# A change to a kernel

A Trainium2 kernel in raw Bass. Each change is traced through the code before it is run; then its result is given, and at the end why.

## The inputs

From the reference program:

~~~python
kernel_name = 'mk_adj_preln_d4_adj_r2_c59c73'
~~~

The reference program's inputs, by name, type and shape:

~~~text
x: float32 [64, 128, 128]
adj: int32 [64, 128, 128]
nodemask: float32 [64, 128]
L0_gnn_W: float32 [128, 128]
L0_gnn_b: float32 [128]
L0_gnn_a: float32 [256]
L1_gnn_W1: float32 [128, 128]
L1_gnn_b1: float32 [128]
L1_gnn_W2: float32 [128, 128]
L1_gnn_b2: float32 [128]
L1_gnn_Wu: float32 [128, 256]
L1_gnn_bu: float32 [128]
L2_gnn_W: float32 [128, 128]
L2_gnn_a_w: float32 [8, 256]
L2_gnn_a_b: float32 [8]
L3_gnn_W1: float32 [64, 128]
L3_gnn_b1: float32 [64]
L3_gnn_g1: float32 [64]
L3_gnn_be1: float32 [64]
L3_gnn_W2: float32 [1, 64]
L3_gnn_b2: float32 [1]
L3_gnn_Wg: float32 [128, 128]
L3_gnn_bg: float32 [128]
L3_gnn_gg: float32 [128]
L3_gnn_beg: float32 [128]
L3_gnn_Wt: float32 [128, 256]
L3_gnn_bt: float32 [128]
~~~

## The kernel

This version passes the check below. Parts that the changes do not touch are left out, as marked.

~~~python
from contextlib import ExitStack
import numpy as np
import concourse.bass as bass
from concourse import mybir
ALU = mybir.AluOpType
ACT = mybir.ActivationFunctionType
F32 = mybir.dt.float32
BF16 = mybir.dt.bfloat16
I32 = mybir.dt.int32
AX = mybir.AxisListType
B, N, C = 64, 128, 128
G = 4
QUADS = B // G
QC = G * N
EPS = 1e-5
# ... lines 16 to 25 stand in the diff
MAXED = (0, 2)
def done(n):
    return n + 1 + BIAS
def constants():
    bf = mybir.dt.np(BF16)
# ... lines 31 to 37 stand in the diff
    dmask = np.ones((N, HID), np.float32)
    dmask[N // 2:, HID - 1] = 0.0
    quarter, row = np.divmod(np.arange(N), 32)
    linrows = np.where(np.isin(row, (0, 2)), np.where(quarter < 2, 0.01, 1.0), 0.0).astype(np.float32).reshape(N, 1)
    slab, half, step, node = np.meshgrid(MAXED, range(2), range(8), range(N), indexing="ij")
    other = (node + 1 + 8 * slab + 32 * half + step) % N
    ends = (np.arange(N)[:, None] == node.reshape(1, -1)) * 1.0 + (np.arange(N)[:, None] == other.reshape(1, -1))
    return {
        "c_linrows": linrows,
        "c_ends": ends.astype(bf),
        "c_ident": np.eye(N, dtype=np.float32),
# ... lines 49 to 55 stand in the diff
class Parts:
    pass
def build(nc, a, out):
    with ExitStack() as ctx:
        k = Parts()
        k.a = a
        k.sb = lambda c, name, shape, dt: c.enter_context(nc.sbuf_tensor(name, shape, dt))
        k.ps = lambda c, name, shape, dt=F32: c.enter_context(nc.psum_tensor(name, shape, dt))
        k.sem = lambda name: ctx.enter_context(nc.semaphore(name))
        sb = lambda name, shape, dt=F32: k.sb(ctx, name, shape, dt)
        k.x = sb("x_all", [N, B * C])
        k.negm = sb("negm", [N, B * N], BF16)
        k.ident = sb("ident", [N, N])
# ... lines 69 to 73 left out
        k.centered, k.normed = k.sem("centered"), k.sem("normed")
        k.norm_sems = [k.sem(f"norm_{n}") for n in ("halves", "parts", "eps_added", "rooted")]
# ... lines 76 to 83 left out
        k.b2 = sb("l1_b2", [C, 1])
        k.wuT = sb("l1_wuT", [C, 2, C])
        k.bu = sb("l1_bu_bc", [N, C])
# ... lines 87 to 101 left out
def phase_load(nc, k, a):
    with ExitStack() as ctx:
# ... lines 104 to 113 left out
        loaded, turned, copied, folded, spread = (k.sem(n) for n in (
# ... lines 115 to 118 left out
        masked = k.sem("masked")
        x_in = [k.sem(f"x_in{i}") for i in range(DEPTH)]
        adj_in = [k.sem(f"adj_in{i}") for i in range(DEPTH)]
        turns = [
            (a["L0_gnn_W"], N, w0T[:, :]), (a["L1_gnn_W1"], N, k.w1T[:, :]), (a["L1_gnn_W2"], N, k.w2T[:, :]),
            (a["L1_gnn_Wu"][:, 0:C], N, k.wuT[:, 0, :]), (a["L1_gnn_Wu"][:, C:2 * C], N, k.wuT[:, 1, :]),
# ... lines 125 to 130 left out
        row = lambda v, n: v.rearrange("(o c) -> o c", o=1).broadcast_to([n, v.shape[0]])
        with nc.Block() as block:
            @block.sync
            def _(sp):
# ... lines 135 to 137 left out
                load(k.ident[:, :], a["c_ident"])
                load(k.identb[:, :], a["c_identb"])
                for i, (src, rows, _) in enumerate(turns):
                    load(raw[0:rows, i, :], src)
# ... lines 142 to 149 left out
                load(k.b2[:, :], col(a["L1_gnn_b2"], C))
                load(k.ab[:, :], col(a["L2_gnn_a_b"], HEADS))
                load(k.b0[:, :], row(a["L0_gnn_b"], N))
                load(k.bu[:, :], row(a["L1_gnn_bu"], N))
                load(k.bt[:, :], row(a["L3_gnn_bt"], N))
                for half in (0, HID):
                    rows = slice(half, half + HID)
                    load(k.pcol[rows, 0:1], col(a["L3_gnn_b1"], HID))
                    load(k.pcol[rows, 1:2], col(a["L3_gnn_g1"], HID))
# ... lines 159 to 176 left out
            def _(pe):
# ... lines 178 to 184 left out
                nc.tensor.transpose(ps[:, 3, N:N + B], nmraw[:, :], k.ident[0:B, 0:B]).then_inc(turned, 1)
# ... lines 186 to 190 left out
            def _(dve):
# ... lines 192 to 198 left out
                EARLY = QUADS - 4
# ... lines 200 to 215 left out
                nc.vector.tensor_reduce(k.c0[:, :], ps[:, 6, 0:2], AX.X, ALU.add).then_inc(spread, 1)
# ... lines 217 to 224 left out
def phase_norm(nc, k, layer):
    with ExitStack() as ctx:
        sb = lambda name: k.sb(ctx, f"n{layer}_{name}", [N, B], F32)
# ... lines 228 to 230 left out
        with nc.Block() as block:
            @block.vector
            def _(dve):
                mean = (k.stats[:, :, 1], k.stats[:, :, 4])
                summed = (k.stats[:, :, 2], k.stats[:, :, 5])
                nc.vector.tensor_tensor(msum[:, :], mean[0], mean[1], ALU.add)
                nc.vector.tensor_tensor(mdif[:, :], mean[0], mean[1], ALU.subtract)
                nc.vector.tensor_tensor(squares[:, :], summed[0], summed[1], ALU.add).then_inc(halves, 1)
# ... lines 239 to 243 left out
                nc.vector.scalar_tensor_tensor(out=ve[:, :], in0=apart[:, :], scalar=0.25, in1=within[:, :],
                                               op0=ALU.mult, op1=ALU.add).then_inc(eps_added, 1)
# ... lines 246 to 257 left out
def normalize(nc, k, pool, xn, layer, g):
    nc.gpsimd.tensor_tensor(quad_rows(xn), quad_rows(k.x[:, bass.ds(g * QC, QC)]), per_row(k.nmean, g),
                            ALU.add).then_inc(k.centered, 1)
    pool.wait_ge(k.centered, normalized(layer, g))
    nc.gpsimd.tensor_tensor(quad_rows(xn), quad_rows(xn), per_row(k.rstd, g), ALU.mult).then_inc(k.normed, 1)
def phase_gat(nc, k):
    phase_norm(nc, k, 0)
    with ExitStack() as ctx:
        sb = lambda name, shape, dt=F32: k.sb(ctx, "g_" + name, shape, dt)
        xn = sb("xn", [N, 2, QC])
        hT = sb("hT", [C, 2, QC])
# ... lines 269 to 277 left out
        sem = lambda name: k.sem("g_" + name)
        transposed, relued, h_mm, h_ready, e_mm, e_copied, leaky, negmax, expd = (sem(n) for n in (
            "transposed", "relued", "h_mm", "h_ready", "e_mm", "e_copied", "leaky", "negmax", "expd"))
        ex_turned, exT_ready, recip, scaled, out_mm, added = (sem(n) for n in (
# ... lines 282 to 293 left out
        with nc.Block() as block:
# ... lines 295 to 305 left out
            def _(pe):
                for s in (transposed, h_mm, e_mm, ex_turned, out_mm):
                    pe.sem_inc(s, BIAS)
                def turn(g, p):
                    pe.wait_ge(k.normed, normalized(0, g))
                    pe.wait_ge(relued, done(g - 1))
                    for i in range(G):
                        last = nc.tensor.transpose(psT[:, b(i)], xn[:, p, b(i)], k.ident[:, :])
                    last.then_inc(transposed, 1)
                def slot(g, p, exists):
                    q = 1 - p
                    if exists(4):
# ... lines 318 to 320 left out
                        pe.wait_ge(added, done(m - 1))
# ... lines 322 to 325 left out
                    if exists(3):
# ... lines 327 to 329 left out
                        for i in range(G):
                            last = nc.tensor.transpose(psD[:, b(i)], ex[:, q, b(i)], k.ident[:, :])
                        last.then_inc(ex_turned, 1)
                    if exists(0):
                        pe.wait_ge(relued, done(g))
                        pe.wait_ge(h_ready, done(g - 1))
                        for i in range(G):
                            last = nc.tensor.matmul(psH[:, b(i)], hT[:, p, b(i)], k.w0[:, :], start=True, stop=True)
                        last.then_inc(h_mm, 1)
                        pe.wait_ge(e_copied, done(g - 1))
                        nc.tensor.matmul(psE[:, :], k.wdst[:, :], hT[:, p, :], start=True, stop=False)
                        nc.tensor.matmul(psE[:, :], k.identb[:, :], k.negm[:, bass.ds(g * QC, QC)], start=False, stop=False)
                        for i in range(G):
                            last = nc.tensor.matmul(psE[:, b(i)], hT[:, p, b(i)], k.wsrc[:, :], start=False, stop=i == G - 1)
                        last.then_inc(e_mm, 1)
                    if exists(-1):
                        turn(g + 1, q)
                turn(0, 0)
                slots(pe, slot)
            @block.scalar
            def _(act):
                for s in (relued, e_copied, expd):
                    act.sem_inc(s, BIAS)
                def relu(g, p):
                    act.wait_ge(transposed, done(g))
                    act.wait_ge(e_mm, done(g - 2))
                    nc.scalar.activation(hT[:, p, :], psT[:, :], ACT.Relu).then_inc(relued, 1)
                def slot(g, p, exists):
                    if exists(2):
# ... lines 359 to 362 left out
                        for i in range(G):
                            last = nc.scalar.activation(ex[:, p, b(i)], el[:, p, b(i)], ACT.Exp, bias=nmx[:, p, i:i + 1],
                                                        accum_out=zs[:, p, i:i + 1])
                        last.then_inc(expd, 1)
                    if exists(0):
                        act.wait_ge(e_mm, done(g))
                        act.wait_ge(expd, done(g - 2))
                        nc.scalar.activation(el[:, p, :], psE[:, :], ACT.Identity, bias=k.c0[:, 0:1]).then_inc(e_copied, 1)
                    if exists(-1):
                        relu(g + 1, 1 - p)
                relu(0, 0)
                slots(act, slot)
            @block.vector
            def _(dve):
                for s in (h_ready, leaky, negmax, exT_ready, recip, scaled, added):
                    dve.sem_inc(s, BIAS)
                def slot(g, p, exists):
                    q = 1 - p
                    if exists(3):
# ... lines 382 to 386 left out
                        dve.wait_ge(added, done(m - 2))
                        nc.vector.tensor_tensor(rzm[:, q, :], rz[:, q, :], k.nmT[:, bass.ds(m * G, G)], ALU.mult).then_inc(scaled, 1)
                    if exists(1):
# ... lines 390 to 395 left out
                        nc.vector.tensor_reduce(nmx[:, q, :], el[:, q, :].rearrange("n (b c) -> n b c", c=N), AX.X, ALU.max,
                                                negate=True).then_inc(negmax, 1)
                    if exists(4):
# ... lines 399 to 401 left out
                        for i in range(G):
                            xs = k.x[:, bass.ds((m * G + i) * C, C)]
                            last = nc.vector.scalar_tensor_tensor(out=xs, in0=psO[:, b(i)], scalar=rzm[:, p, i:i + 1], in1=xs,
                                                                  op0=ALU.mult, op1=ALU.add)
                        last.then_inc(added, 1)
# ... lines 407 to 411 left out
                    if exists(4):
                        m = g - 4
                        dve.wait_ge(added, done(m))
                        ln_stats(nc, k, m)
                    if exists(0):
                        dve.wait_ge(h_mm, done(g))
                        nc.vector.tensor_tensor(
                            hs[:, bass.ds(g * QC, QC)].rearrange("n (b c) -> n b c", c=C),
                            psH[:, :].rearrange("n (b c) -> n b c", c=C),
                            k.b0[:, :].unsqueeze(1).broadcast_to([N, G, C]), ALU.add).then_inc(h_ready, 1)
                slots(dve, slot)
def phase_maxpass(nc, k):
# ... lines 424 to 443 stand in the diff
        consts, padded, transposed, relued, m2_mm, m2_copied, m1_mm, m1_copied = (sem(n) for n in (
# ... lines 445 to 454 stand in the diff
                for u in (0, 1):
                    quad(2 * t + (u + 1), 1 - u, True, True)
            quad(QUADS - 1, 1, True, False)
        with nc.Block() as block:
            @block.sync
            def _(sp):
                sp.dma_start(sel[:, :], k.a["c_sel"]).then_inc(consts, 16)
                sp.dma_start(nhot[:, :], k.a["c_nhot"]).then_inc(consts, 16)
                sp.wait_ge(consts, 32)
            @block.gpsimd
            def _(pool):
                def step(g, p):
                    pool.wait_ge(transposed, done(g - 2))
                    normalize(nc, k, pool, xn[:, p, :], 1, g)
                with pool.Fori(0, QUADS // 2) as t:
                    for u in (0, 1):
                        step(2 * t + u, u)
            @block.tensor
            def _(pe):
# ... lines 474 to 479 stand in the diff
                    for i in range(G):
                        last = nc.tensor.transpose(psF[:, b(i)], xn[:, p, b(i)], k.ident[:, :])
                    last.then_inc(transposed, 1)
                def second(g, p):
                    pe.wait_ge(relued, done(g))
                    nc.tensor.matmul(psF[:, :], k.w2T[:, :], hT[:, p, :], start=True, stop=True).then_inc(m2_mm, 1)
                def first(g, p):
                    pe.wait_ge(m2_copied, done(g))
# ... lines 488 to 503 stand in the diff
                def select(g, i, r):
                    n = (g * G + i) * NG + r
# ... lines 506 to 523 stand in the diff
                    for at in range(ITEMS):
                        if at + 1 < ITEMS:
                            prepare(g, *divmod(at + 1, NG))
# ... lines 527 to 539 stand in the diff
                first(0, 0)
                prepare(0, 0, 0)
                quads(pe, quad)
                update(QUADS - 1, 1)
            @block.scalar
            def _(act):
                for s in (relued, m2_copied, m1_copied, tT_ready, onehot_ready, mT_ready):
                    act.sem_inc(s, BIAS)
                act.wait_ge(consts, 32)
                def relu(g, p):
                    act.wait_ge(transposed, done(g))
                    act.wait_ge(u_mm, done(g - 2))
                    nc.scalar.activation(hT[:, p, :], psF[:, :], ACT.Relu).then_inc(relued, 1)
# ... lines 553 to 568 stand in the diff
                    nc.scalar.activation(flat(tableT), psTT[:, 0:w], ACT.Copy).then_inc(tT_ready, 1)
                    act.wait_ge(match_mm, done(n))
                    nc.scalar.activation(flat(onehot), psC[:, 0:w], ACT.Relu, bias=nhot[:, 0:1]).then_inc(onehot_ready, 1)
# ... lines 572 to 588 stand in the diff
                first(0, 0)
                quads(act, quad)
# ... lines 591 to 671 stand in the diff
                statistics(QUADS - 1)
def phase_heads(nc, k):
    phase_norm(nc, k, 2)
    with ExitStack() as ctx:
        sb = lambda name, shape, dt=F32: k.sb(ctx, "a_" + name, shape, dt)
        HC = HEADS * N
        ROWS = 3 * HEADS
        KR = ROWS + 3
        S2 = 32
        SR = S2 + HEADS
        xn = sb("xn", [N, 2, QC])
        hT = sb("hT", [C, QC])
# ... lines 684 to 697 left out
        bounced = k.sem("a_bounced")
        psF, psA, psO = (k.ps(ctx, "a_" + n, [N, QC]) for n in ("psF", "psA", "psO"))
        psE = k.ps(ctx, "a_psE", [N, 2, HC])
        sem = lambda name: k.sem("a_" + name)
        grounded, consts, cleared, transposed, relued, h_mm, h_ready, s_mm, s_split = (sem(n) for n in (
            "grounded", "consts", "cleared", "transposed", "relued", "h_mm", "h_ready", "s_mm", "s_split"))
        placed, e_mm, e_copied, leaky, negmax, expd = (sem(n) for n in (
            "placed", "e_mm", "e_copied", "leaky", "negmax", "expd"))
        recip, scaled, att_mm, att_ready, out_mm, added = (sem(n) for n in (
            "recip", "scaled", "att_mm", "att_ready", "out_mm", "added"))
# ... lines 708 to 720 left out
        with nc.Block() as block:
            @block.sync
            def _(sp):
# ... lines 724 to 727 left out
                for g in range(QUADS):
                    p = g % 2
                    sp.wait_ge(s_split, done(4 * g + 3))
                    for half, first in ((0, 0), (1, S2)):
                        sp.dma_start(bounce[p, half].rearrange("t h c -> h t c"), parts[first:first + HEADS, p, :, :]).then_inc(bounced, 16)
# ... lines 733 to 747 left out
            def _(pe):
# ... lines 749 to 752 left out
                def turn(g, p):
                    pe.wait_ge(k.normed, normalized(2, g))
                    pe.wait_ge(h_ready, done(g - 1))
                    for i in range(G):
                        last = nc.tensor.transpose(psF[:, b(i)], xn[:, p, b(i)], k.ident[:, :])
                    last.then_inc(transposed, 1)
                def node_scores(g):
                    pe.wait_ge(relued, done(g))
                    nc.tensor.matmul(psF[0:SR, :], wa[:, :], hT[:, :], start=True, stop=True).then_inc(s_mm, 1)
                def hidden(g):
                    pe.wait_ge(s_split, done(4 * g + 1))
                    for i in range(G):
                        last = nc.tensor.matmul(psF[:, b(i)], hT[:, b(i)], k.wl2[:, :], start=True, stop=True)
                    last.then_inc(h_mm, 1)
                def slot(g, p, i, behind, ahead):
                    n = g * G + i
                    if behind(0):
                        pe.wait_ge(placed, 32 * g + 32)
                        pe.wait_ge(leaky, done(n - 2))
                        for half in (0, 1):
                            at = psE[:, i % 2, half * 512:(half + 1) * 512]
# ... lines 774 to 779 left out
                    if behind(4):
                        pe.wait_ge(att_ready, done(n - 4))
                        if i == 0:
                            pe.wait_ge(added, done(g - 2))
# ... lines 784 to 803 left out
            def _(act):
                for s in (relued, h_ready, e_copied, expd):
                    act.sem_inc(s, BIAS)
                def relu(g):
                    act.wait_ge(transposed, done(g))
                    act.wait_ge(h_mm, done(g - 1))
                    nc.scalar.activation(hT[:, :], psF[:, :], ACT.Relu).then_inc(relued, 1)
                def hidden(g, p):
                    act.wait_ge(h_mm, done(g))
                    act.wait_ge(out_mm, done(G * g - (G + 1)))
                    nc.scalar.activation(hs[:, p, :], psF[:, :], ACT.Copy).then_inc(h_ready, 1)
                def slot(g, p, i, behind, ahead):
                    n = g * G + i
                    if behind(2):
# ... lines 818 to 821 left out
                        for h in range(HEADS):
                            last = nc.scalar.activation(ex[:, i % 2, b(h)], eu[:, i % 2, b(h)], ACT.Exp,
                                                        bias=nmx[:, i % 2, h:h + 1], accum_out=zs[:, i % 2, h:h + 1])
                        last.then_inc(expd, 1)
                    if behind(0):
                        act.wait_ge(e_mm, done(n))
                        act.wait_ge(expd, done(n - 2))
                        nc.scalar.activation(eu[:, i % 2, :], psE[:, i % 2, :], ACT.Relu, scale=0.99).then_inc(e_copied, 1)
# ... lines 830 to 837 left out
            def _(dve):
# ... lines 839 to 848 left out
                def split_scores(g, p, placed_before=True):
# ... lines 850 to 852 left out
                    nc.vector.tensor_scalar(parts[:, p, 0, :], psF[0:SR, :], ab[:, 0:1], None, ALU.add).then_inc(s_split, 1)
                    dve.wait_ge(s_split, done(4 * g))
                    nc.vector.scalar_tensor_tensor(out=rest[:, :], in0=psF[0:SR, :], scalar=ab[:, 0:1], in1=parts[:, p, 0, :],
                                                   op0=ALU.add, op1=ALU.subtract).then_inc(s_split, 1)
# ... lines 857 to 860 left out
                def finish(g):
                    dve.wait_ge(out_mm, done(g * G + (G - 1)))
                    xs = k.x[:, bass.ds(g * QC, QC)]
                    nc.vector.tensor_tensor(xs, psO[:, :], xs, ALU.add).then_inc(added, 1)
                    dve.wait_ge(added, done(g))
                    ln_stats(nc, k, g)
                def slot(g, p, i, behind, ahead):
# ... lines 868 to 883 left out
                    if behind(1):
                        m = n - 1
                        dve.wait_ge(e_copied, done(m))
                        nc.vector.scalar_tensor_tensor(out=eu[:, odd, :], in0=psE[:, odd, :], scalar=0.01, in1=eu[:, odd, :],
                                                       op0=ALU.mult, op1=ALU.add).then_inc(leaky, 1)
# ... lines 889 to 898 left out
DUP = N + HID
# ... lines 900 to 924 left out
def phase_pair_inputs(nc, k, hd, split, ends, p1T2):
    with ExitStack() as ctx:
        xn = k.sb(ctx, "i_xn", [N, 2, QC], F32)
        hT = k.sb(ctx, "i_hT", [C, 2, QC], F32)
        rest = k.sb(ctx, "i_rest", [N, 2, G * HID], F32)
        psT, psY = k.ps(ctx, "i_psT", [N, QC]), k.ps(ctx, "i_psY", [N, 2, QC])
        sem = lambda name: k.sem("i_" + name)
        consts, transposed, relued, copied, y_mm, high_ready, rest_ready, mid_ready, low_ready = (sem(n) for n in (
            "consts", "transposed", "relued", "copied", "y_mm", "high_ready", "rest_ready", "mid_ready", "low_ready"))
        b = lambda i: slice(i * N, (i + 1) * N)
        part = lambda g, t: split[:, bass.ds(g * (G * 3 * HID), G * 3 * HID)].rearrange("n (b t o) -> n b t o", b=G, t=3)[:, :, t, :]
        rows = lambda v: v.rearrange("n (b o) -> n b o", o=HID)
# ... lines 937 to 940 left out
        with nc.Block() as block:
# ... lines 942 to 969 left out
            def _(act):
                for s in (relued, high_ready):
                    act.sem_inc(s, BIAS)
                def step(g, p):
# ... lines 974 to 976 left out
                    nc.scalar.activation(hT[:, p, :], psT[:, :], ACT.Relu).then_inc(relued, 1)
                    act.wait_ge(y_mm, done(g))
                    nc.scalar.activation(part(g, 0), rows(psY[:, p, 0:G * HID]), ACT.Copy, scale=-1.0).then_inc(high_ready, 1)
                quads(act, step)
            @block.vector
            def _(dve):
# ... lines 983 to 985 left out
                def step(g, p):
# ... lines 987 to 996 left out
                    nc.vector.tensor_copy(part(g, 1), rows(rest[:, p, :])).then_inc(mid_ready, 1)
                    dve.wait_ge(mid_ready, done(g))
                    nc.vector.tensor_tensor(part(g, 2), rows(rest[:, p, :]), part(g, 1), ALU.subtract).then_inc(low_ready, 1)
                quads(dve, step)
def windows(hd, n, s):
    one = hd[:, bass.ds(n * DUP, N)]
    far = hd[:, bass.ds(n * DUP + (1 + DS * s), N)]
    part = list(one.ap)[0]
    return (bass.AP(one.tensor, one.offset, [part, [0, 2], [0, DS], [1, N]]),
            bass.AP(far.tensor, far.offset, [part, [HID // 2, 2], [1, DS], [1, N]]))
def phase_pair_hidden(nc, k, hd, split, ends, p1T2, hidden, alpha, beta, diag0):
    with ExitStack() as ctx:
        sb = lambda name, shape, dt=F32: k.sb(ctx, "v_" + name, shape, dt)
# ... lines 1010 to 1022 left out
        psS = k.ps(ctx, "v_psS", [N, 512])
        sem = lambda name: k.sem("v_" + name)
        cleared, consts, sub_done, vabs_done, aabs_done, max_done, w_mm, evacuated, squared, totals, folded, algebra, rooted, own_mm = (sem(n) for n in (
            "cleared", "consts", "sub_done", "vabs_done", "aabs_done", "max_done", "w_mm", "evacuated", "squared", "totals", "folded", "algebra", "rooted", "own_mm"))
        weighed = sem("weighed")
        stored = [sem(f"stored{s}") for s in range(SLABS)]
# ... lines 1029 to 1035 left out
        with nc.Block() as block:
# ... lines 1037 to 1055 left out
            def _(dve):
# ... lines 1057 to 1061 left out
                def step(n, buf0):
                    def larger(s):
                        one, far = windows(hd, n, s)
                        dve.wait_ge(w_mm, done((n - 1) * SLABS + s))
                        nc.vector.tensor_tensor(slab(s), one, far, ALU.max).then_inc(max_done, 1)
                    def subtract(s):
                        one, far = windows(hd, n, s)
                        dve.wait_ge(w_mm, done((n - 1) * SLABS + s))
                        nc.vector.tensor_tensor(slab(s), one, far, ALU.subtract).then_inc(sub_done, 1)
# ... lines 1071 to 1080 left out
                nc.vector.tensor_reduce(tot[:, 1:2], hsq[:, :], AX.X, ALU.add).then_inc(totals, 1)
# ... lines 1082 to 1087 left out
                b1, g1, be1, w2, b2 = (k.pcol[:, i:i + 1] for i in range(5))
# ... lines 1089 to 1131 left out
            def _(pe):
# ... lines 1133 to 1167 left out
                nc.tensor.matmul(psS[:, 4:5], spread[0:HID, :], ones[0:HID, 0:1], start=True, stop=True).then_inc(own_mm, 1)
def phase_pair_scores(nc, k, hd, hy, hidden, alpha, beta, diag0, scratch, ystats):
    with ExitStack() as ctx:
        sb = lambda name, shape, dt=F32: k.sb(ctx, "s_" + name, shape, dt)
# ... lines 1172 to 1180 left out
        rows = sb("rows", [N, 512])
# ... lines 1182 to 1194 left out
        sem = lambda name: k.sem("s_" + name)
        consts, cleared, set_up, unfolded, prefilled, arelu_done, vrelu_done, affine_done, leaky_done, p0_mm, p1_mm = (sem(n) for n in (
            "consts", "cleared", "set_up", "unfolded", "prefilled", "arelu_done", "vrelu_done", "affine_done", "leaky_done", "p0_mm", "p1_mm"))
        rows_ready, turned, rot_ready, fwd_ready, m_mm, negmax, expd = (sem(n) for n in (
            "rows_ready", "turned", "rot_ready", "fwd_ready", "m_mm", "negmax", "expd"))
        recip, dg_ready, att_mm, att_ready, hg_mm, hg_ready, y_mm, y_ready, counted = (sem(n) for n in (
            "recip", "dg_ready", "att_mm", "att_ready", "hg_mm", "hg_ready", "y_mm", "y_ready", "counted"))
        hx_ready = sem("hx_ready")
        loaded = [sem(f"loaded{i}") for i in range(4)]
        written = [sem("written0"), sem("written1")]
        back = [sem("back0"), sem("back1")]
# ... lines 1206 to 1217 left out
        with nc.Block() as block:
# ... lines 1219 to 1259 left out
            def _(dve):
# ... lines 1261 to 1278 left out
                nc.vector.scalar_tensor_tensor(out=rowbias[:, :], in0=psA[:, 1:2], scalar=linrows[:, 0:1], in1=k.pcol[:, 4:5],
                                               op0=ALU.mult, op1=ALU.add).then_inc(set_up, 1)
# ... lines 1281 to 1285 left out
                def step(n, p, t, zero, one, two, three, four, five, six, seven):
# ... lines 1287 to 1301 left out
                    if six:
# ... lines 1303 to 1308 left out
                        nc.vector.tensor_scalar(dg[:, p, :], k.ident[:, :], rz[:, p:p + 1], None, ALU.mult).then_inc(dg_ready, 1)
                    if five:
# ... lines 1311 to 1313 left out
                        nc.vector.tensor_reduce(nmx[:, q:q + 1], psM[:, 0:N], AX.X, ALU.max, negate=True).then_inc(negmax, 1)
# ... lines 1315 to 1327 left out
                    if four:
# ... lines 1329 to 1331 left out
                        nc.vector.tensor_tensor(fwd[:, p, :], wide[:, p, 0:N], wide[:, p, N:2 * N], ALU.add).then_inc(fwd_ready, 1)
                graphs(dve, step)
            @block.scalar
            def _(act):
# ... lines 1336 to 1342 left out
                def step(n, p, t, zero, one, two, three, four, five, six, seven):
# ... lines 1344 to 1349 left out
                    if one:
# ... lines 1351 to 1353 left out
                        nc.scalar.activation(rows[:, :], psR[:, q, :], ACT.Identity, bias=rowbias[:, 0:1]).then_inc(rows_ready, 1)
# ... lines 1355 to 1357 left out
                    if seven:
                        m = n - 7
                        act.wait_ge(y_mm, done(m))
                        nc.scalar.activation(hy[:, bass.ds(m * C, C)], psA[:, 128:256], ACT.Identity,
                                             bias=k.pcol[:, 5:6]).then_inc(y_ready, 1)
# ... lines 1363 to 1376 left out
            def _(pe):
# ... lines 1378 to 1393 left out
                def second(m, p):
                    pe.wait_ge(leaky_done, done(2 * m + 1))
                    for q in range(4):
                        last = nc.tensor.matmul(psR[32 * q:32 * q + 32, p, :], place[:, 1, :],
                                                hid[:, 2 + q // 2, (q % 2) * 512:(q % 2) * 512 + 512], start=False, stop=True)
                    last.then_inc(p1_mm, 1)
# ... lines 1400 to 1435 left out
def phase_output(nc, k, hd, hy, ystats, out):
    with ExitStack() as ctx:
        sb = lambda name, shape, dt=F32: k.sb(ctx, "o_" + name, shape, dt)
# ... lines 1439 to 1444 left out
        psU = k.ps(ctx, "o_psU", [N, 2, 512])
        sem = lambda name: k.sem("o_" + name)
        algebra, rooted, scaled, leaky, h_copied, u_mm, biased, res_ready = (sem(n) for n in (
            "algebra", "rooted", "scaled", "leaky", "h_copied", "u_mm", "biased", "res_ready"))
        stored = [sem("stored0"), sem("stored1")]
# ... lines 1450 to 1454 left out
        with nc.Block() as block:
            @block.vector
            def _(dve):
# ... lines 1458 to 1473 left out
                def relu(g, p):
                    dve.wait_ge(scaled, done(g))
                    nc.vector.scalar_tensor_tensor(out=yn[:, p, :], in0=yn[:, p, :], scalar=0.01, in1=yn[:, p, :],
                                                   op0=ALU.mult, op1=ALU.max).then_inc(leaky, 1)
                def step(g, p, t, next=True):
                    if next:
                        relu(g + 1, 1 - p)
                    dve.wait_ge(u_mm, done(g))
                    dve.wait_ge(res_ready, done(g - 2))
                    nc.vector.tensor_tensor(
                        t1[:, p, :].rearrange("n (b c) -> n b c", c=C), psU[:, p, :].rearrange("n (b c) -> n b c", c=C),
                        k.bt[:, :].unsqueeze(1).broadcast_to([N, G, C]), ALU.add).then_inc(biased, 1)
                    dve.wait_ge(biased, done(g))
                    dve.wait_ge(stored[p], 16 * t + 16)
                    nc.vector.tensor_tensor(res[:, p, :], t1[:, p, :], k.x[:, bass.ds(g * QC, QC)], ALU.add).then_inc(res_ready, 1)
# ... lines 1489 to 1495 left out
            def _(pool):
                pool.sem_inc(h_copied, BIAS)
                def step(g, p, t):
                    pool.wait_ge(u_mm, done(g - 2))
# ... lines 1500 to 1504 left out
            def _(act):
# ... lines 1506 to 1509 left out
                def step(g, p, t):
                    act.wait_ge(u_mm, done(g - 2))
# ... lines 1512 to 1515 left out
            def _(pe):
                pe.sem_inc(u_mm, BIAS)
                def step(g, p, t):
                    pe.wait_ge(h_copied, done(g))
                    pe.wait_ge(leaky, done(g))
                    pe.wait_ge(biased, done(g - 2))
# ... lines 1522 to 1524 left out
                    last.then_inc(u_mm, 1)
# ... lines 1526 to 1555 left out
~~~

## The check

Each version is built for the chip and then run in the instruction-level simulator with its race detector on. The run must end, and the outputs must be finite and agree with the reference within bounds. A version can fail by a data race, a semaphore race, a deadlock, NaN or inf, wrong values, a read of memory that it has not written, or a refusal by the build. The simulator fills memory that was never written with NaN and refuses most reads of bytes that still belong to an earlier tile. The race detector takes semaphore waits and drains, with what follows from them, as order. Queue order serves between TensorE's matmuls and transposes, except in the row-tile case below; on another engine it does not order a compute instruction's write after an earlier compute instruction's read, whatever the distance. It also counts as data races, when nothing orders them, two engines on one PSUM bank and 32-partition quadrant, reads included; two matmuls from different row tiles of one tiling mode into one bank and quadrant; and two Pool instructions in which different Q7 cores both read or both write the same 16 partitions, the cores being counted from each operand's start partition. A wait on an engine's compute instruction covers its earlier compute instructions. Most reads of SBUF or PSUM bytes last written under another tensor's name are refused, padding included.

## Change 1, to the kernel above

~~~diff
--- before.py
+++ after.py
@@ -16,10 +16,10 @@
 BIG = float(2.0 ** 60)
 LOWEST = -3.0e38
 HEADS = 8
-BLK = 6
-NBLK = (N + BLK - 1) // BLK
+BLK = 5
+NBLK = 28
 SUB = 2 ** BLK
-NCH = NBLK // 2
+NCH = NBLK // 4
 NG = (NCH + 3) // 4
 HID = C // 2
 BIAS = 12
@@ -31,7 +31,7 @@
     subset = np.arange(SUB)
     sel = np.zeros((N, NBLK * SUB), np.float32)
     for j in range(N):
-        blk, t = divmod(j, BLK)
+        t, blk = divmod(j, NBLK)
         sel[j, blk * SUB:(blk + 1) * SUB] = 2.0 * ((subset >> t) & 1) - 1.0
     nhot = 1.0 - sum((subset >> t) & 1 for t in range(BLK))
     blockind = np.tile(np.repeat(np.eye(HEADS), QC, axis=1), (3, 1))
@@ -49,7 +49,7 @@
         "c_identb": np.eye(N, dtype=np.float32).astype(bf),
         "c_sel": sel.astype(bf),
         "c_blockind": blockind.astype(bf),
-        "c_nhot": np.tile(nhot, 2).astype(np.float32).reshape(N, 1),
+        "c_nhot": np.tile(nhot, 4).astype(np.float32).reshape(N, 1),
         "c_dmask": dmask,
         "c_fold": np.tile(np.eye(HID, dtype=np.float32), (2, 2)),
     }
@@ -424,20 +424,20 @@
     phase_norm(nc, k, 1)
     with ExitStack() as ctx:
         sb = lambda name, shape, dt=F32: k.sb(ctx, "m_" + name, shape, dt)
-        PADN = NBLK * BLK
         xn = sb("xn", [N, 2, QC])
         hT = sb("hT", [C, 2, QC])
         m1 = sb("m1", [C, 2, QC])
-        m2 = sb("m2", [C, 2, G, PADN])
+        m2 = sb("m2", [C, 2, QC])
         table = sb("table", [C, G, NBLK, SUB])
         tableT = sb("tableT", [N, 2, 4, C])
         onehot = sb("onehot", [N, 2, 4, N])
-        part = sb("part", [C, G, NG, N])
+        part = sb("part", [C, 2, NG, N])
         mx = sb("mx", [C, QC])
+        both = sb("both", [C, QC])
         mT = sb("mT", [C, 2, QC])
-        upd = sb("upd", [N, QC])
         sel = sb("sel", [N, NCH * 128], BF16)
         nhot = sb("nhot", [N, 1])
+        one = sb("one", [1, N])
         psF, psTT, psC, psU = (k.ps(ctx, "m_" + n, [N, QC]) for n in ("psF", "psTT", "psC", "psU"))
         psS = k.ps(ctx, "m_psS", [N, 4, 512])
         sem = lambda name: k.sem("m_" + name)
@@ -445,10 +445,11 @@
             "consts", "padded", "transposed", "relued", "m2_mm", "m2_copied", "m1_mm", "m1_copied"))
         grown, tabled, t_turned, tT_ready, match_mm, onehot_ready = (sem(n) for n in (
             "grown", "tabled", "t_turned", "tT_ready", "match_mm", "onehot_ready"))
-        selected, reduced, merged, summed, mT_ready, u_mm, biased, added = (sem(n) for n in (
-            "selected", "reduced", "merged", "summed", "mT_ready", "u_mm", "biased", "added"))
+        selected, reduced, merged, summed, mT_ready, u_mm, added = (sem(n) for n in (
+            "selected", "reduced", "merged", "summed", "mT_ready", "u_mm", "added"))
         b = lambda i: slice(i * N, (i + 1) * N)
         ITEMS = G * NG
+        chunks = lambda r: range(4 * r, min(4 * r + 4, NCH))
         def quads(eng, quad):
             quad(0, 0, False, True)
             with eng.Fori(0, QUADS // 2 - 1) as t:
@@ -474,6 +475,7 @@
                 for s in (transposed, m2_mm, m1_mm, t_turned, match_mm, selected, u_mm):
                     pe.sem_inc(s, BIAS)
                 pe.wait_ge(consts, 32)
+                pe.wait_ge(padded, 1)
                 def turn(g, p):
                     pe.wait_ge(k.normed, normalized(1, g))
                     pe.wait_ge(m1_copied, done(g - 1))
@@ -488,16 +490,15 @@
                     nc.tensor.matmul(psF[:, :], k.w1T[:, :], hT[:, p, :], start=True, stop=True).then_inc(m1_mm, 1)
                 def prepare(g, i, r):
                     n = (g * G + i) * NG + r
-                    chunks = range(4 * r, min(4 * r + 4, NCH))
                     if r == 0:
                         pe.wait_ge(tabled, done(g * G + i))
                     pe.wait_ge(tT_ready, done(n - 1))
-                    for c in chunks:
+                    for c in chunks(r):
                         last = nc.tensor.transpose(psTT[:, b(c % 4)],
-                                                   table[:, i, 2 * c:2 * c + 2, :].rearrange("z q s -> z (q s)"), k.ident[:, :])
+                                                   table[:, i, 4 * c:4 * c + 4, :].rearrange("z q s -> z (q s)"), k.ident[:, :])
                     last.then_inc(t_turned, 1)
                     pe.wait_ge(onehot_ready, done(n - 1))
-                    for c in chunks:
+                    for c in chunks(r):
                         last = nc.tensor.matmul(psC[:, b(c % 4)], sel[:, c * 128:(c + 1) * 128],
                                                 k.mask1[:, bass.ds((g * G + i) * N, N)], start=True, stop=True)
                     last.then_inc(match_mm, 1)
@@ -506,18 +507,20 @@
                     par = (i * NG + r) % 2
                     pe.wait_ge(tT_ready, done(n))
                     pe.wait_ge(onehot_ready, done(n))
-                    pe.wait_ge(reduced, done(n - 2))
-                    for c in range(4 * r, min(4 * r + 4, NCH)):
-                        for q in (0, 1):
+                    pe.wait_ge(reduced, done(n - 1))
+                    for c in chunks(r):
+                        for q in range(4):
                             rows = slice(SUB * q, SUB * q + SUB)
-                            last = nc.tensor.matmul(psS[:, 2 * par + q, b(c % 4)], tableT[rows, par, c % 4, :],
+                            last = nc.tensor.matmul(psS[:, q, b(c % 4)], tableT[rows, par, c % 4, :],
                                                     onehot[rows, par, c % 4, :], start=True, stop=True)
                     last.then_inc(selected, 1)
                 def update(g, p):
+                    pe.wait_ge(added, done(g - 1))
+                    nc.tensor.matmul(psU[:, :].rearrange("n (b c) -> n b c", c=C), one[:, :],
+                                     k.bu[0:1, :].unsqueeze(1).broadcast_to([1, G, C]), start=True, stop=False)
                     pe.wait_ge(mT_ready, done(g))
-                    pe.wait_ge(biased, done(g - 1))
                     for i in range(G):
-                        nc.tensor.matmul(psU[:, b(i)], hT[:, p, b(i)], k.wuT[:, 0, :], start=True, stop=False)
+                        nc.tensor.matmul(psU[:, b(i)], hT[:, p, b(i)], k.wuT[:, 0, :], start=False, stop=False)
                         last = nc.tensor.matmul(psU[:, b(i)], mT[:, p, b(i)], k.wuT[:, 1, :], start=False, stop=True)
                     last.then_inc(u_mm, 1)
                 def quad(g, p, prev, next):
@@ -527,13 +530,13 @@
                         elif next:
                             prepare(g + 1, 0, 0)
                         select(g, *divmod(at, NG))
-                        if at == NG - 1 and prev:
+                        if at == 0 and next:
+                            turn(g + 1, 1 - p)
+                        if at == 1 and next:
+                            second(g + 1, 1 - p)
+                        if at == 1 and prev:
                             update(g - 1, 1 - p)
-                        if at == NG - 1 and next:
-                            turn(g + 1, 1 - p)
-                        if at == NG and next:
-                            second(g + 1, 1 - p)
-                        if at == NG + 1 and next:
+                        if at == 2 and next:
                             first(g + 1, 1 - p)
                 turn(0, 0)
                 second(0, 0)
@@ -553,16 +556,14 @@
                 def second(g, p):
                     act.wait_ge(m2_mm, done(g))
                     act.wait_ge(tabled, done(g * G - (G + 1)))
-                    act.wait_ge(padded, 1)
-                    nc.scalar.activation(m2[:, p, :, 0:N], psF[:, :].rearrange("z (b n) -> z b n", n=N), ACT.Identity,
-                                         bias=k.b2[:, 0:1]).then_inc(m2_copied, 1)
+                    nc.scalar.activation(m2[:, p, :], psF[:, :], ACT.Identity, bias=k.b2[:, 0:1]).then_inc(m2_copied, 1)
                 def first(g, p):
                     act.wait_ge(m1_mm, done(g))
                     act.wait_ge(summed, done(g - 2))
                     nc.scalar.activation(m1[:, p, :], psF[:, :], ACT.Identity, bias=k.b1[:, 0:1]).then_inc(m1_copied, 1)
                 def item(g, at):
                     n = g * ITEMS + at
-                    w = min(4, NCH - 4 * (at % NG)) * N
+                    w = len(chunks(at % NG)) * N
                     flat = lambda t: t[:, at % 2, :, :].rearrange("r c n -> r (c n)")[:, 0:w]
                     act.wait_ge(t_turned, done(n))
                     act.wait_ge(selected, done(n - 2))
@@ -572,17 +573,17 @@
                 def update(g, p):
                     act.wait_ge(summed, done(g))
                     act.wait_ge(u_mm, done(g - 2))
-                    nc.scalar.activation(mT[:, p, :], mx[:, :], ACT.Relu).then_inc(mT_ready, 1)
+                    nc.scalar.activation(mT[:, p, :], both[:, :], ACT.Relu).then_inc(mT_ready, 1)
                 def quad(g, p, prev, next):
                     for at in range(ITEMS):
                         item(g, at)
+                        if at == 1 and next:
+                            relu(g + 1, 1 - p)
                         if at == 1 and prev:
                             update(g - 1, 1 - p)
-                        if at == NG and next:
-                            relu(g + 1, 1 - p)
-                        if at == NG + 1 and next:
+                        if at == 2 and next:
                             second(g + 1, 1 - p)
-                        if at == NG + 2 and next:
+                        if at == 3 and next:
                             first(g + 1, 1 - p)
                 relu(0, 0)
                 second(0, 0)
@@ -591,81 +592,88 @@
                 update(QUADS - 1, 1)
             @block.vector
             def _(dve):
-                for s in (tabled, reduced, merged, summed, biased, added):
+                for s in (tabled, reduced, merged, summed, added):
                     dve.sem_inc(s, BIAS)
+                nc.vector.memset(one[:, :], 1.0)
                 nc.vector.memset(table[:].rearrange("z b k s -> z (b k s)"), 0.0).then_inc(padded, 1)
                 dve.wait_ge(padded, 1)
-                nc.vector.memset(table[:, :, 0:NBLK, 0], LOWEST)
-                nc.vector.memset(m2[:, :, :, N:PADN].rearrange("z p b j -> z (p b) j"), LOWEST).then_inc(padded, 1)
+                nc.vector.memset(table[:, :, 0:NBLK, 0], LOWEST).then_inc(padded, 1)
                 dve.wait_ge(padded, 2)
                 def tables(g, p, i, steps=range(BLK)):
                     n = g * G + i
                     if steps[0] == 0:
                         dve.wait_ge(m2_copied, done(g))
                         dve.wait_ge(t_turned, done(n * NG - ((G - 1) * NG + 1)))
-                    node = m2[:, p, i, :].rearrange("z (k t) -> z k t", t=BLK)
                     for t in steps:
                         w = 2 ** t
+                        blocks = min(NBLK, N - NBLK * t)
+                        node = m2[:, p, i * N + NBLK * t:i * N + NBLK * t + blocks].unsqueeze(2)
                         if t > 0:
                             dve.wait_ge(grown, n * (BLK - 1) + t)
-                        nc.vector.tensor_tensor(table[:, i, 0:NBLK, w:2 * w], table[:, i, 0:NBLK, 0:w],
-                                                node[:, :, t:t + 1].broadcast_to([C, NBLK, w]),
+                        nc.vector.tensor_tensor(table[:, i, 0:blocks, w:2 * w], table[:, i, 0:blocks, 0:w],
+                                                node.broadcast_to([C, blocks, w]),
                                                 ALU.max).then_inc(grown if t < BLK - 1 else tabled, 1)
                 def reduce(g, at):
                     n = g * ITEMS + at
                     i, r = divmod(at, NG)
-                    w = min(4, NCH - 4 * r) * N
+                    w = len(chunks(r)) * N
                     dve.wait_ge(selected, done(n))
-                    dve.wait_ge(merged, done(g * G + (i - G)))
-                    nc.vector.tensor_reduce(
-                        part[:, i, r, :],
-                        psS[:, 2 * (at % 2):2 * (at % 2) + 2, 0:w].rearrange("z q (c i) -> z i q c", i=N),
-                        AX.XY, ALU.max).then_inc(reduced, 1)
+                    dve.wait_ge(merged, done(g * G + (i - 2)))
+                    nc.vector.tensor_reduce(part[:, i % 2, r, :], psS[:, :, 0:w].rearrange("z q (c i) -> z i q c", i=N),
+                                            AX.XY, ALU.max).then_inc(reduced, 1)
                 def merge(g, i):
                     dve.wait_ge(reduced, done(g * ITEMS + (i * NG + (NG - 1))))
-                    dve.wait_ge(mT_ready, done(g - 1))
-                    nc.vector.tensor_reduce(mx[:, b(i)], part[:, i, :, :].rearrange("z r i -> z i r"), AX.X,
-                                            ALU.max).then_inc(merged, 1)
+                    dve.wait_ge(summed, done(g - 1))
+                    nc.vector.tensor_tensor(mx[:, b(i)], part[:, i % 2, 0, :], part[:, i % 2, 1, :], ALU.max).then_inc(merged, 1)
                 def add_own(g, p):
                     dve.wait_ge(merged, done(g * G + (G - 1)))
-                    nc.vector.tensor_tensor(mx[:, :], mx[:, :], m1[:, p, :], ALU.add).then_inc(summed, 1)
+                    dve.wait_ge(mT_ready, done(g - 1))
+                    nc.vector.tensor_tensor(both[:, :], mx[:, :], m1[:, p, :], ALU.add).then_inc(summed, 1)
                 def update(g):
                     dve.wait_ge(u_mm, done(g))
-                    dve.wait_ge(added, done(g - 1))
-                    nc.vector.tensor_tensor(
-                        upd[:, :].rearrange("n (b c) -> n b c", c=C), psU[:, :].rearrange("n (b c) -> n b c", c=C),
-                        k.bu[:, :].unsqueeze(1).broadcast_to([N, G, C]), ALU.add).then_inc(biased, 1)
-                    dve.wait_ge(biased, done(g))
                     xs = k.x[:, bass.ds(g * QC, QC)]
-                    nc.vector.scalar_tensor_tensor(out=xs, in0=upd[:, :], scalar=0.0, in1=xs, op0=ALU.max,
+                    nc.vector.scalar_tensor_tensor(out=xs, in0=psU[:, :], scalar=0.0, in1=xs, op0=ALU.max,
                                                    op1=ALU.add).then_inc(added, 1)
                 def statistics(g):
                     dve.wait_ge(added, done(g))
                     ln_stats(nc, k, g)
                 EARLY, LATE = range(BLK - 2), range(BLK - 2, BLK)
                 def quad(g, p, prev, next):
-                    def ahead(i, steps):
-                        if next:
-                            tables(g + 1, 1 - p, i, steps)
                     for at in range(ITEMS):
                         reduce(g, at)
-                        if at % NG == NG - 1:
-                            merge(g, at // NG)
                         if at == 0:
                             if prev:
                                 add_own(g - 1, 1 - p)
-                            tables(g, p, G - 1, EARLY)
+                            tables(g, p, 2, LATE)
                         if at == 1:
-                            tables(g, p, G - 1, LATE)
-                        if at == 3 and prev:
-                            update(g - 1)
-                        if at == 4 and prev:
-                            statistics(g - 1)
-                        if at >= 5 and at < 5 + 2 * (G - 1):
-                            i, half = divmod(at - 5, 2)
-                            ahead(i, LATE if half else EARLY)
-                for i in range(G - 1):
+                            merge(g, 0)
+                            tables(g, p, 3, EARLY)
+                        if at == 2:
+                            tables(g, p, 3, LATE)
+                        if at == 3:
+                            merge(g, 1)
+                            if next:
+                                tables(g + 1, 1 - p, 0, EARLY)
+                        if at == 4:
+                            if prev:
+                                update(g - 1)
+                            if next:
+                                tables(g + 1, 1 - p, 0, LATE)
+                        if at == 5:
+                            merge(g, 2)
+                            if next:
+                                tables(g + 1, 1 - p, 1, EARLY)
+                            if prev:
+                                statistics(g - 1)
+                        if at == 6 and next:
+                            tables(g + 1, 1 - p, 1, LATE)
+                        if at == 7:
+                            merge(g, 3)
+                            if next:
+                                tables(g + 1, 1 - p, 2, EARLY)
+                for i in range(2):
                     tables(0, 0, i)
+                tables(0, 0, 2, EARLY)
                 quads(dve, quad)
                 add_own(QUADS - 1, 1)
                 update(QUADS - 1)
~~~

### Trace

1. The hunks in order.
   - Constants: `BLK` 5, `NBLK` 28, `SUB` 32, `NCH` 7, and `NG` stays derived: (7+3)//4 = 2.
   - `sel`: node j goes to `t, blk = divmod(j, NBLK)`.
   - `c_nhot`: tiled 4 times.
   - Buffers: `m2` loses its padding, `part` has 2 slots, `both` and `one` are new, `upd` is gone.
   - Semaphores: `biased` is gone. `chunks` becomes shared.
   - PE: waits on `padded`; 4 blocks per chunk; four 32-row tiles per select, into `psS[:, q]`; `update` opens with a bias matmul; the hooks in `quad` move.
   - ACT: `m2` is copied without a `padded` wait, `mT` is read from `both`, and the hooks move.
   - DVE: tables, `reduce`, `merge`, `add_own`, `update` and the `quad` schedule are rewritten.

2. Constants. `NBLK * SUB` = 896 and `NCH * 128` = 896, so the `c_sel` load matches. 32·4 = 128 rows fit `nhot`. Node 127 gives t = 4, blk = 15, so t stays below 5. For a mask m and subset s the score is |m∧s| − |m∧¬s| + 1 − |s|, which is 1 only when m equals s. Blocks 16 to 27 have no node at t = 4, so a subset with bit 4 scores at most 0 there and `ACT.Relu` gives 0. The values agree.

3. Are the unwritten table entries safe to read? At t = 4, `blocks = min(28, 128 - 112)` = 16, so entries 16 to 31 of blocks 16 to 27 keep the value from `nc.vector.memset(table[:]..., 0.0)`. They are finite and are multiplied by 0. The first memset covers them under the same name.

4. Table reuse. For n, the wait `t_turned, done(n * NG - ((G - 1) * NG + 1))` with G = 4, NG = 2 is done(2n − 7). The last item of graph n − 4 is 2(n − 4) + 1 = 2n − 7, so it matches. `grown` gains 4 per graph, and step t waits on 4n + t: at n = 0, t = 4 the wait is 4, reached by steps 0 to 3. The slice `m2[:, p, 28t + 128i : ...]` ends at 128(i + 1) for t = 4. Those counts hold.

5. The new `one`. It is written by `nc.vector.memset(one[:, :], 1.0)`, before the table memset that increments `padded`. PE waits with `pe.wait_ge(padded, 1)`, and a wait on an engine's compute instruction covers its earlier compute instructions. The bias matmul has K = 1, fp32 operands in SBUF, and 512 output columns in one bank of `psU`. Its `start=True` clears the bank's bits and sets those of every column, and the later matmuls with `start=False` then add, as the Trainium skill's page on PSUM describes for the written bits. `psU` is protected from the reader by `pe.wait_ge(added, done(g - 1))`.

6. Row tiles in `select`. Rows 32q to 32q+31 write `psS[:, q, ...]`, so each row tile keeps its own bank; the first item fills 4·128 columns and the second 3·128. `pe.wait_ge(reduced, done(n - 1))` holds back the next write until the DVE has read all four banks. `psF`, `psTT`, `psC`, `psU` and four banks of `psS` make 8 banks.

7. `part` and `mx`. `reduce` waits on `merged, done(g * G + (i - 2))`. `merge(g, 0)` runs at item 1, before the i = 2 reduce at item 4. `merge` waits on `summed, done(g - 1)`, which `add_own` supplies at item 0. `both` is rewritten only after `mT_ready, done(g - 1)`. These are ordered.

8. Moved hooks, first trip. Quad 0 has prev False and next True. PE item 0: `turn(1)`. PE item 1: `second(1)`, which waits on `relued, done(1)` = 14. ACT item 1: `relu(1)` waits on `transposed, done(1)` and on `u_mm, done(-1)` = 12, which is met by `pe.sem_inc(s, BIAS)`. Then `relued` reaches 14 and `second(1)` goes on. Quad 0 completes its hooks.

9. Moved hooks, quad 1 (prev and next True, p = 1). Can `relu(2)` start? ACT at item 1 runs `relu(g + 1, 1 - p)` first, then `update(g - 1, 1 - p)`. `relu(2)` carries `act.wait_ge(u_mm, done(g - 2))` with g = 2, so it needs `u_mm` ≥ done(0) = 13. The only increments of `u_mm` are the starting 12 and `last.then_inc(u_mm, 1)` in PE's `update`. So PE `update(0)` must finish first.

10. Where is PE's `update(0)`? In quad 1 at item 1, the code runs `second(g + 1, 1 - p)` and only then `update(g - 1, 1 - p)`. `second(2)` carries `pe.wait_ge(relued, done(2))` = 15. `relued` stands at 14 after `relu(0)` and `relu(1)`, and the fifteenth count comes from `relu(2)`. So PE stops ahead of `update(0)`, waiting on ACT, and ACT stops in `relu(2)`, waiting on PE.

11. Does another path break this? `update(0)` on PE also needs `mT_ready, done(0)`, which ACT's `update(0)` gives. That call comes after `relu(2)` in ACT's stream at the same item. A second cycle therefore exists: `relu(2)` needs `u_mm` 13, which needs `mT_ready` 13, which ACT issues only after `relu(2)`. `hT` has two slots, so the wait guards a real reuse and nothing else raises `u_mm`. In the earlier order PE's `update` came at item `NG - 1`, before `turn` and `second`, and ACT's `update` at item 1 preceded `relu` at item `NG`.

12. Is the order affected by parity or the loop? `quads` calls `quad(0, 0, False, True)` and then loop trips with both flags True, so quad 1 is reached on every run. The `relu` wait is in printed, unchanged lines.

13. Remaining places. DVE `update(0)` at item 4 of quad 1 waits on `u_mm, done(0)` too, and stalls behind the same point. The bias of `m2` and the `tabled, done(g * G - (G + 1))` guard remain exact: 4g − 5 is the last graph of quad g − 2.

14. Weighing. Tables, row tiles, the bias matmul and buffer reuse show no fault in the printed lines. The moved hooks make a wait cycle between PE and ACT, and another through ACT alone, in quad 1 of the max pass on every schedule. The forecast is a deadlock.

Verdict before the run: it deadlocks (chance of passing: 3 in 100).

### Result

The version deadlocked.

~~~text
DeadlockException: Deadlock detected!
simulate(): machine quiescent with 10 timeline(s) still parked — deadlock:
  Core 0: PE waits for ACT, ACT waits for PE.
  The program has branches, so an instruction said to be still to come may never run.
  Core 0: PE is stuck at I-1788 (Matmult, kernel.py:487): m_relued (Sem138) is 14 and must be >= 15. ACT I-2659 (Activation, kernel.py:555) would add 1, but ACT is stuck at it; 1 more instruction would add to it.
  Core 0: ACT is stuck at I-2659 (Activation, kernel.py:555): m_u_mm (Sem154) is 12 and must be >= 13. PE I-1803 (Matmult, kernel.py:524) would add 1, but comes 11 instructions after I-1788, where PE is stuck; 3 more instructions would add to it.
  Core 0: PL is stuck at I-9225 (FusedRegOps, just before kernel.py:259): m_transposed (Sem137) is 15 and must be >= 16. PE I-1742 (Matmult, kernel.py:483) adds 1 on each pass of its loop, and PE is stuck in that loop at I-1788; 1 more instruction would add to it.
  Core 0: SP is stuck at I-3570 (EventSemaphore, just after kernel.py:463): barrier_Pool_Activation_PE_DVE_SP_release (Sem97) is 0 and must be >= 1. PL I-3573 (EventSemaphore) would add 4, but comes 11 instructions after I-9225, where PL is stuck; 7 more instructions would add to it.
  Core 0: DVE is stuck at I-3050 (RegisterAlu, just before kernel.py:622): m_selected (Sem149) is 22 and must be >= 23. PE I-1732 (Matmult, kernel.py:514) adds 1 on each pa
~~~

## Trying a fix

Steps 9 to 11 found it: PE line 487 (`second(2)`) has `m_relued` 14 and needs 15, while ACT line 555 (`relu(2)`) has `m_u_mm` 12 and needs 13. Both streams must run `update` before their item-1 hook, since ACT's `mT_ready` precedes `u_mm`.

~~~diff
--- before.py
+++ after.py
@@ -533,8 +533,8 @@
                         if at == 0 and next:
                             turn(g + 1, 1 - p)
+                        if at == 1 and prev:
+                            update(g - 1, 1 - p)
                         if at == 1 and next:
                             second(g + 1, 1 - p)
-                        if at == 1 and prev:
-                            update(g - 1, 1 - p)
                         if at == 2 and next:
                             first(g + 1, 1 - p)
@@ -578,8 +578,8 @@
                     for at in range(ITEMS):
                         item(g, at)
+                        if at == 1 and prev:
+                            update(g - 1, 1 - p)
                         if at == 1 and next:
                             relu(g + 1, 1 - p)
-                        if at == 1 and prev:
-                            update(g - 1, 1 - p)
                         if at == 2 and next:
                             second(g + 1, 1 - p)
~~~

In quad g, DVE's `add_own(g - 1)` at item 0 feeds ACT's `update`, then PE's `update` raises `u_mm`, then `relu(g + 1)` and `second(g + 1)` follow. No wait points backwards, and the buffer guards stay. The deadlock hid everything after quad 1's start: the K = 1 bias matmul sharing `psU` with full-height matmuls could still count as a row-tile race or give wrong values. Neither seems likely enough to outweigh the closed cycle. Chance of passing: 86 in 100.

The patched version stopped with an error in the simulator.

~~~text
RuntimeError: I-1794: start=False matmul into m_psU outside an open accumulation group in that PSUM bank (none started, already stopped, or the data belongs to another group): missing start=True?
~~~

### A second try, on top of the first

The first try's cycle no longer shows; this error, in PE's `update`, was hidden behind it. The message refuses a `start=False` matmul, I-1794, into `m_psU` because no accumulation group is open in that bank. The bias matmul opens one group over all 512 columns. At i = 0 the `hT` matmul adds to it, and then the `mT` matmul, printed with `stop=True`, closes it. At i = 1 the `hT` matmul therefore finds it stopped. Before the change each i opened its own group with `start=True`; the change to `start=False` set the fault off while `stop=True` stayed on every i. The repair keeps one group open until the last of the eight products. Restoring `start=True` would discard the bias. `psE` in `phase_gat` already uses `stop=i == G - 1`.

~~~diff
--- before.py
+++ after.py
@@ -522,5 +522,5 @@
                     for i in range(G):
                         nc.tensor.matmul(psU[:, b(i)], hT[:, p, b(i)], k.wuT[:, 0, :], start=False, stop=False)
-                        last = nc.tensor.matmul(psU[:, b(i)], mT[:, p, b(i)], k.wuT[:, 1, :], start=False, stop=True)
+                        last = nc.tensor.matmul(psU[:, b(i)], mT[:, p, b(i)], k.wuT[:, 1, :], start=False, stop=i == G - 1)
                     last.then_inc(u_mm, 1)
                 def quad(g, p, prev, next):
~~~

The group now runs from the bias matmul to the `mT` matmul at i = 3, which also raises `u_mm`, so DVE reads only a closed group. Every column is written once by the bias and then added to twice, as the sum requires. `psE` passes with the same shape of group. The remaining risk is a race report on the K = 1 tile beside full-height ones, or a fault in later quads that neither run reached; both look smaller than the mended fault. Chance of passing: 87 in 100.

The patched version passed the check.

The patched version passed; it was not run on a chip. The passing run and the two messages confirm the wait cycle first and the closed group second. The two swaps were tested together, not singly, though by the code each is needed. They cure the cycle and keep the tables, row tiles and bias matmul, giving up only `second` ahead of `update` on PE and `relu` ahead of it on ACT. The `stop` edit meets the simulator's group rule.

## Why change 1 failed

A call that waits for a count has to stand after the call that lets that count be given, on each engine of the loop. The order comes from the hooks in the two `quad` functions. Before the change, PE ran `update` at item `NG - 1`, ahead of `turn` there and `second` at `NG`, and ACT ran `update` at item 1, ahead of `relu` at `NG`.

The second fault has its own rule: in this kernel the simulator takes a `start=False` matmul only into a group that is still open, so the stop belongs on the group's last matmul alone. Before the change, each i opened and closed its own group.

A chip would hang on the first fault too; the Trainium skill's page on hangs names an unsatisfiable set of semaphore waits as a cause. For the second, the Trainium skill's page on PSUM says that setting the last-matmul flag has no observable effect on hardware, so the refusal is the simulator's.

The trace in hindsight. Steps 9 to 11 decided the first fault, and they hold.

Step 13 is false where it says DVE's `update(0)` at item 4 "waits on `u_mm, done(0)` too, and stalls". DVE never gets there. The message has it waiting for `selected` 23 at 22, which is done(10), item 2 of quad 1, the wait in `reduce`.

The second cycle of step 11, which step 14 calls one "through ACT alone", runs from ACT's `relu(2)` through PE's `update(0)` back to ACT's own `update(0)`. It is sound by the code. The message reports the PE and ACT pair, and the patched version has neither cycle.

Step 5 argues from the written bits alone and leaves out the `stop=True` on every i, so step 14 is wrong to count the bias matmul among the parts that "show no fault": the simulator refused its group once the cycle was gone. The patched version keeps the tables, the row tiles and the bias matmul, so those are settled for the simulator only.

To carry over. When hooks in a software-pipelined loop are moved on two engines, list for each moved wait the increment that meets it, and check in the first trip with both flags True that no wait depends, through the other engine, on an increment that stands behind that wait in its own engine's order. A wait ahead of an increment is harmless where it can be met without that increment. When several accumulation groups are merged into one, move the stop flag with the start flag: the first matmul alone starts the group and the last alone stops it.
